# A change to a kernel

A Trainium2 kernel in raw Bass. Each change is traced through the code before it is run; then its result is given, and at the end why.

## The inputs

From the reference program:

~~~python
kernel_name = 'mk_adaln_d2_jaxref_r8_9ad184'
~~~

The reference program's inputs, by name, type and shape:

~~~text
L0_attn_x: float32 [8, 512, 128]
L0_ffn_shared_w1: float32 [512, 128]
L0_ffn_shared_b1: float32 [512]
L0_ffn_shared_w2: float32 [128, 512]
L0_ffn_shared_b2: float32 [128]
L0_ffn_router_w: float32 [8, 128]
L0_ffn_router_b: float32 [8]
L0_ffn_spec_w1: float32 [8, 512, 128]
L0_ffn_spec_b1: float32 [8, 512]
L0_ffn_spec_w2: float32 [8, 128, 512]
L0_ffn_spec_b2: float32 [8, 128]
L0_c: float32 [8, 128]
L0_wmod: float32 [128, 768]
L1_attn_W_qkv: float32 [16, 128, 24]
L1_attn_W_out: float32 [16, 8, 128]
L1_ffn_wf: float32 [128, 128]
L1_ffn_uf: float32 [128, 128]
L1_ffn_bf: float32 [128]
L1_ffn_wi: float32 [128, 128]
L1_ffn_ui: float32 [128, 128]
L1_ffn_bi: float32 [128]
L1_ffn_wc: float32 [128, 128]
L1_ffn_uc: float32 [128, 128]
L1_ffn_bc: float32 [128]
L1_ffn_wo: float32 [128, 128]
L1_ffn_uo: float32 [128, 128]
L1_ffn_bo: float32 [128]
L1_ffn_in_c: float32 [128]
L1_c: float32 [8, 128]
L1_wmod: float32 [128, 768]
~~~

## The kernel

This version passes the check below. Parts that the changes do not touch are left out, as marked.

~~~python
from contextlib import ExitStack
import numpy as np
import concourse.bass as bass
from concourse import mybir
F32 = mybir.dt.float32
F32R = mybir.dt.float32r
BF16 = mybir.dt.bfloat16
ALU = mybir.AluOpType
ACT = mybir.ActivationFunctionType
AX_X = mybir.AxisListType.X
P = 128
NB = 8
S = 512
D = 128
NT = S // P
NE = 9
NR = NE - 1
FF = 512
NC = FF // P
NU = NE * NC
VCH = (3,)
LAG = 3
RING = 6
NH = 16
HD = D // NH
LN_EPS = 1e-5
SIM_EPS = 1e-8
TINY = 1e-37
BIG = 1e30
NPART = 3
KROWS = NPART * NPART * HD
KMAX = KROWS + NPART
VW = 32
FG = 4
MAX_UNITS = [(0, (0, 1, 2, 3)), (1, (0, 1)), (1, (2, 3))] + [(t, (n,)) for t in (2, 3) for n in range(4)]
NM = NH // 4 * len(MAX_UNITS)
UNITS = [u for n in (0, 2) for u in (((n, 0, 0),), ((n, 1, 0), (n, 3, 3 * P)), ((n + 1, 0, 0),),
                                     ((n + 1, 1, 0), (n + 1, 3, 3 * P)), ((n, 2, 0), (n + 1, 2, 2 * P)))]
# ... lines 39 to 46 stand in the diff
A_TH, A_HT, A_COMB, A_RBC, A_EXP, A_OT = 5, 7, 10, 13, 19, 25
P_RSTD1, P_NORM, P_RSTD2 = 1, 8, 28
Y_AT = 8
def wait_low(eng, s, b, i):
    e, c = divmod(i, NC)
    mine = [j for j in range(NC) if (j in VCH) == (c in VCH)]
    eng.wait_ge(s["glv" if c in VCH else "gl"], NE * len(mine) * b + len(mine) * e + mine.index(c) + 1)
class Chain:
    def __init__(self, eng, sem, per, start=0):
        self.eng, self.sem, self.per, self.start = eng, sem, per, start
        self.base, self.n = start, 0
    def batch(self, b):
        assert self.n in (0, self.per), (self.n, self.per)
        self.base, self.n = self.start + b * self.per, 0
    def did(self, ins):
        ins.then_inc(self.sem, 1)
        self.n += 1
    def wait(self):
        self.eng.wait_ge(self.sem, self.base + self.n)
def layer0(nc, ins, X, modT, dram, out, stop):
    modrow_d, comb_d = dram("modrow_d", [NB, 4 * D]), dram("comb_d", [NR, S])
    with ExitStack() as ctx:
        def sb(name, shape, dt=F32):
            return ctx.enter_context(nc.sbuf_tensor(name, shape, dt))
        def sem(name):
            return ctx.enter_context(nc.semaphore("a_" + name))
        ident, ones, rank = sb("ident", [P, P]), sb("ones", [P, P]), sb("rank", [P, NR])
        w1h, w1l = sb("w1h", [P, NE, FF], F32R), sb("w1l", [P, NE, FF], F32R)
        w2h, w2l = sb("w2h", [P, NE, NC, D], F32R), sb("w2l", [P, NE, NC, D], F32R)
        b1, b2 = sb("b1", [P, NE, NC]), sb("b2", [P, NE])
        rw, rb = sb("rw", [P, NR]), sb("rb", [P, NR])
        cT, silu = sb("cT", [P, 2, NB]), sb("silu", [P, 2, NB])
        wmod = sb("wmod", [P, 2, 6, D])
        gmag = sb("gmag", [P, 2, NB])
        modrow, rmag = sb("modrow", [NB, 4, D]), sb("rmag", [NB, 2, D])
        BC = sb("BC", [P, NB, 4, D])
        half, eps, tiny = sb("half", [P, NT]), sb("eps", [P, NT]), sb("tiny", [P, NT])
        xs, x1 = sb("xs", [P, NT, D]), sb("x1", [P, NT, D])
        stats, mv, rstd = sb("stats", [P, NT, 6]), sb("mv", [P, NT, 2]), sb("rstd", [P, NT])
        n_tok, h_tok = sb("n_tok", [P, NT, D]), sb("h_tok", [P, NT, D])
        hT, rbc, oT = sb("hT", [P, S]), sb("rbc", [P, S]), sb("oT", [P, S])
# ... lines 88 to 104 left out
        PS = ctx.enter_context(nc.psum_tensor("PS", [P, 8, 512], F32))
        AUX = PS[:, 0, :]
# ... lines 107 to 123 left out
        def _(sp):
# ... lines 125 to 143 left out
            def share_weights(b):
# ... lines 145 to 147 left out
                if isinstance(b, int) and b == 0:
                    sp.wait_ge(s["wlo"], NE)
                for part, lo, hi in (("wb1", 0, 2), ("wb2", 2, NR)):
                    sp.dma_start(WB[:, lo:hi, :].rearrange("p e n -> p (e n)"),
                                 comb_d[lo:hi].rearrange("(o e) n -> o (e n)", o=1).broadcast_to([P, (hi - lo) * S])
                                 ).then_inc(s[part], 16)
# ... lines 154 to 166 left out
        def _(pool):
# ... lines 168 to 208 left out
            def pair(b, after=True):
                for i in range(NU):
                    low_part(b, i)
                    if after:
# ... lines 213 to 226 left out
        def _(act):
            act.wait_ge(s["early"], EARLY)
            act.activation(silu[:, :, :], cT[:, :, :], ACT.Tanh, scale=0.5).then_inc(s["tanhc"], 1)
            def copy_hT(b):
                act.wait_ge(s["hT_ps"], b + 1)
                act.copy(hT[:, :], AUX).then_inc(s["hT"], 1)
# ... lines 233 to 235 left out
            def copy_norms(b):
                act.wait_ge(s["rbc_ps"], b + 1)
                act.copy(rbc[:, :], AUX).then_inc(s["rbc"], 1)
# ... lines 239 to 242 left out
            def copy_oT(b):
                act.wait_ge(s["oT_ps"], b + 1)
                act.copy(oT[:, :], AUX).then_inc(s["oT"], 1)
# ... lines 246 to 251 left out
            def gelu(b, i):
                e, c = divmod(i, NC)
                act.wait_ge(s["mm1"], NU * b + i + 1)
                if not (isinstance(b, int) and b == 0 and i < RING):
# ... lines 256 to 270 left out
            def pair(b, after=True):
                for i in range(NU):
# ... lines 273 to 277 left out
                    if after:
# ... lines 279 to 291 left out
        def _(pe):
# ... lines 293 to 309 left out
            def dots(b, j):
# ... lines 311 to 313 left out
                if j == 0 and not (isinstance(b, int) and b == 0):
# ... lines 315 to 322 left out
            def attend(b, j):
                pe.wait_ge(s["E"], NT * b + j + 1)
                i = pe.matmul(AUX, h_tok[:, j, :], R[:, j, :], start=(j == 0), stop=(j == NT - 1))
# ... lines 326 to 347 left out
            def first_product(b, i):
# ... lines 349 to 351 left out
                if isinstance(b, int) and b == 0 and c == 0:
                    pe.wait_ge(s["wlo"], e + 1)
                if not (isinstance(b, int) and b == 0 and i < 3):
                    pe.wait_ge(s["g"], NU * b + i - 2)
                cols = slice(c * P, (c + 1) * P)
# ... lines 357 to 359 left out
            def second_product(b, i):
                e, c = divmod(i, NC)
                wait_low(pe, s, b, i)
                if c == 0 and not (isinstance(b, int) and b == 0 and e < 2):
# ... lines 364 to 378 left out
            def pair(b, before=True, after=True):
                for i in range(NU):
# ... lines 381 to 387 left out
                    if before and i == T_Z:
                        transpose_z(b - 1)
                    if after:
# ... lines 391 to 394 left out
                        if T_DOTS <= i < T_DOTS + NT:
                            if before and i == T_DOTS + 1:
# ... lines 397 to 408 left out
            pair(0, before=False)
            with pe.Fori(1, NB - 1) as b:
                pair(b)
            pair(NB - 1, after=False)
            transpose_z(NB - 1)
        @block.vector
        def _(dve):
# ... lines 416 to 449 left out
            def statistics(src):
                for t in range(NT):
                    dve.bn_stats(stats[:, t, :], src[:, t, :])
                dve.drain()
                for t in range(NT):
                    i = dve.bn_aggr(mv[:, t, :], stats[:, t, :])
                i.then_inc(s["stat"], 1)
# ... lines 457 to 463 left out
            def start_tokens(b):
                ch.batch(b)
                dve.wait_ge(s["x_in"], 16 * b + 16)
                statistics(xs)
# ... lines 468 to 487 left out
            def attention_out(b):
# ... lines 489 to 501 left out
                statistics(x1)
# ... lines 503 to 505 left out
            def second_modulation(b):
                dve.wait_ge(s["h2_ps"], b + 1)
                dve.tensor_scalar(h2T[:, :], AUX, modT[:, 0, 4, bass.ds(b, 1)], modT[:, 0, 3, bass.ds(b, 1)], ALU.mult,
                                  ALU.add).then_inc(s["h2T"], 1)
            def split_h2(b):
                dve.wait_ge(s["h2T"], b + 1)
                if not (isinstance(b, int) and b == 0):
# ... lines 513 to 553 left out
            def high_part(b, i):
                dve.wait_ge(s["g"], NU * b + i + 1)
                if not (isinstance(b, int) and b == 0 and i < RING):
# ... lines 557 to 562 left out
            def expert_out(b, e):
                dve.wait_ge(s["mm2"], NU * b + NC * (e + 1))
                if e == 0:
                    if not (isinstance(b, int) and b == 0):
# ... lines 567 to 592 left out
            def pair(b, before=True, after=True):
                for i in range(NU):
# ... lines 595 to 601 left out
                    if before and i == V_Z:
                        finish(b - 1)
                    if after:
# ... lines 605 to 624 left out
                if after:
                    split_h2(b + 1)
                expert_out(b, NE - 1)
            pair(0, before=False)
            with dve.Fori(1, NB - 1) as b:
                pair(b)
            pair(NB - 1, after=False)
            finish(NB - 1)
def layer1(nc, ins, out, X, modT, dram, stop):
    q_d, k_d = dram("q_d", [NPART, HD, NH, S], BF16), dram("k_d", [NPART, NPART, HD, NH, S], BF16)
    mx_d, o_d = dram("mx_d", [NPART, NH * S], BF16), dram("o_d", [2, P, S])
    with ExitStack() as ctx:
        def sb(name, shape, dt=F32):
            return ctx.enter_context(nc.sbuf_tensor(name, shape, dt))
        def sem(name):
            return ctx.enter_context(nc.semaphore("b_" + name))
        eye, one, maskf = sb("eye", [P, P]), sb("one", [P, 1]), sb("maskf", [P, 2, P])
        eye16, mask16, maskT16 = sb("eye16", [P, P], BF16), sb("mask16", [P, P], BF16), sb("maskT16", [P, P], BF16)
        ones16 = sb("ones16", [NPART, S], BF16)
        wq, wout = sb("wq", [P, 3, D]), sb("wout", [P, D])
        wsum, yscale = sb("wsum", [P, 1]), sb("yscale", [P, NB])
        gw, gbias, gbh = sb("gw", [P, 8, D]), sb("gbias", [P, 5]), sb("gbh", [P, 2])
        half, eps = sb("halfb", [P, NT]), sb("epsb", [P, NT])
        stat3, mv3, rstd3 = sb("stat3", [P, NT, 6]), sb("mv3", [P, NT, 2]), sb("rstd3", [P, NT])
        n3 = sb("n3", [P, NT, D])
        h3 = sb("h3", [P, S])
        qf, kf, left = sb("qf", [P, S]), sb("kf", [P, S]), sb("left", [P, S])
        q3, k3 = sb("q3", [P, NPART, S], BF16), sb("k3", [P, NPART, S], BF16)
        QST, KST = sb("QST", [KMAX, 2, NH, S], BF16), sb("KST", [KMAX, 2, NH, S], BF16)
        VA = sb("VA", [P, 2, NT, NH, VW])
        nm = sb("nm", [P, 2, NH, NT])
        nmT, nleft = sb("nmT", [NH * NT, P]), sb("nleft", [NH * NT, P])
        nm3 = sb("nm3", [NH * NT, NPART, P], BF16)
        W = sb("W", [P, 2, UG, S])
        OT = sb("OT", [P, 2, S])
        Z, rz, zT = sb("Z", [P, HD + 1, S // HD]), sb("rz", [P, S // HD]), sb("zT", [P, S])
        stat4, mv4, rstd4 = sb("stat4", [P, NT, 6]), sb("mv4", [P, NT, 2]), sb("rstd4", [P, NT])
        n4 = sb("n4", [P, NT, D])
        h4 = sb("h4", [P, S])
        gates, cst = sb("gates", [P, 3, S]), sb("cst", [P, S])
        keep, new = sb("keep", [P, S]), sb("new", [P, S])
        XO, cu = sb("XO", [P, NB, S]), sb("cu", [P, S])
        PS = ctx.enter_context(nc.psum_tensor("PB", [P, 8, S], F32))
# ... lines 668 to 674 stand in the diff
        block = ctx.enter_context(nc.Block())
        loads = [(eye[:, :], ins["ident"]), (wout[:, :], ins["wout"]),
                 (wq[:, :, :], ins["wq"]), (maskf[:, :, :], ins["mask"]), (gw[:, :, :], ins["gw"]),
                 (gbias[:, :], ins["gbias"])]
        LOADS = 16 * len(loads)
        def bodies(eng, body):
            body(0, 0, False, True, True)
            with eng.Fori(0, (NB - 4) // 2) as r:
                for k in range(2):
                    body(2 * r + k + 1, (k + 1) % 2, True, True, True)
            body(NB - 3, (NB - 3) % 2, True, True, True)
            body(NB - 2, (NB - 2) % 2, True, True, False)
            body(NB - 1, (NB - 1) % 2, True, False, False)
        @block.sync
        def _(sp):
            for dst, src in loads:
                sp.dma_start(dst, src).then_inc(s["loads"], 16)
            sp.wait_ge(s["const"], 1)
            for par in range(2):
                sp.dma_start(KST[KROWS:KMAX, par, :, :],
# ... lines 695 to 716 stand in the diff
                sp.wait_ge(s["mxd"], 16 * b + 16)
                sp.dma_start(QST[KROWS:KMAX, par, :, :].rearrange("p n q -> p (n q)"), mx_d).then_inc(s["mxs"], 16)
            def keep_out(b, bank):
                sp.wait_ge(s[f"po{bank}"], b + 1)
                sp.dma_start(o_d[bank], OT[:, bank, :]).then_inc(s[f"od{bank}"], 16)
            def reshape_out(b, bank):
                sp.wait_ge(s[f"od{bank}"], 16 * b + 16)
                for n in (range(0, 12), range(12, NH))[bank]:
# ... lines 725 to 743 stand in the diff
            with sp.Fori(0, NB // FG) as r:
                for k in range(FG):
                    sp.wait_ge(s["fin"], FG * r + k + 1)
                    sp.dma_start(out[FG * r + k].rearrange("(t p) d -> p t d", p=P),
                                 X[:, FG * r + k, :, :]).then_inc(s["store"], 16)
            sp.wait_ge(s["store"], 16 * NB)
        @block.gpsimd
        def _(pool):
            pool.memset(half[:, :], -0.5)
            pool.memset(eps[:, :], LN_EPS)
            pool.memset(one[:, :], 1.0)
            pool.memset(nm[:, :, :, :], 0.0)
            pool.memset(ones16[:, :], 1.0).then_inc(s["const"], 1)
            pool.memset(VA[:, :, :, :, :], 0.0).then_inc(s["zero"], 1)
            pool.wait_ge(s["zero"], 1)
            for j in range(4):
                c = (j % 3) * (HD + 1) + HD
                i = pool.memset(VA[:, :, :, 4 * j:4 * j + 4, c:c + 1].rearrange("p a k n o -> p (a k) (n o)"), 1.0)
            i.then_inc(s["zero"], 1)
            ch = Chain(pool, s["pool_b"], 1)
            ch4 = Chain(pool, s["dve_p"], 1)
            def inverse_root(ch, dst, src, ready):
                ch.did(pool.tensor_tensor(dst, src, eps[:, :], ALU.add))
                ch.wait()
                pool.tensor_tensor(dst, dst, half[:, :], ALU.pow).then_inc(ready, 1)
            def rstd_third(b):
                ch.batch(b)
                pool.wait_ge(s["st3"], b + 1)
                inverse_root(ch, rstd3[:, :], mv3[:, :, 1], s["rs3"])
            def rstd_fourth(b):
                ch4.batch(b)
                pool.wait_ge(s["st4"], b + 1)
                inverse_root(ch4, rstd4[:, :], mv4[:, :, 1], s["rs4"])
            pool.wait_ge(s["const"], 1)
            rstd_third(0)
            rstd_third(1)
            def body(b, par, before, after, ahead):
                if before:
                    rstd_fourth(b - 1)
                if ahead:
                    rstd_third(b + 2)
            bodies(pool, body)
            rstd_fourth(NB - 1)
        @block.scalar
        def _(act):
            act.wait_ge(s["loads"], LOADS)
            def copy_q(b):
                act.wait_ge(s["q_ps"], b + 1)
                act.activation(qf[:, :], AUX, ACT.Copy, scale=float(HD) ** -0.5).then_inc(s["qf"], 1)
            def copy_k(b):
                act.wait_ge(s["k_ps"], b + 1)
                act.copy(kf[:, :], AUX).then_inc(s["kf"], 1)
            def exps(b, v):
                j = v // UG
                act.wait_ge(s["sT"], NV * b + v + 1)
                if v % UG == 0 and not (isinstance(b, int) and b == 0 and j < 2):
                    act.wait_ge(s["pv"], 4 * b + j - 1)
                act.activation(W[:, j % 2, v % UG, :], PS[:, 3 + v % 3, :], ACT.Exp).then_inc(s["w"], 1)
            def copy_out(b, bank):
                act.wait_ge(s["pv"], 4 * b + 3 + bank)
                act.copy(OT[:, bank, :], PS[:, OUT[bank], :]).then_inc(s[f"po{bank}"], 1)
            def gate(b, k):
                act.wait_ge(s["g_ps"], 4 * b + k + 1)
                if k == 3:
                    act.activation(XO[:, b, :], AUX, ACT.Identity, bias=gbias[:, 3:4]).then_inc(s["xo"], 1)
                    return
                act.activation(gates[:, k, :], AUX, ACT.Tanh, bias=gbh[:, k:k + 1] if k < 2 else gbias[:, 2:3],
                               scale=0.5 if k < 2 else 1.0).then_inc(s["gate"], 1)
            for b in range(2):
                copy_q(b)
                copy_k(b)
            def body(b, par, before, after, ahead):
                for v in range(NV):
                    exps(b, v)
                    if before and v in GATES:
                        gate(b - 1, GATES.index(v))
                    if ahead and v == C_Q:
                        copy_q(b + 2)
                    if ahead and v == C_K:
                        copy_k(b + 2)
                    if v == C_OUT:
                        copy_out(b, 0)
                copy_out(b, 1)
            bodies(act, body)
            for k in range(4):
                gate(NB - 1, k)
            act.wait_ge(s["cu_ps"], 1)
            act.copy(cu[:, :], PS[:, 4, :]).then_inc(s["cu"], 1)
            with act.Fori(0, NB // FG) as r:
                for k in range(FG):
                    act.wait_ge(s["pre"], FG * r + k + 1)
                    act.activation(W[:, 0, k, :], W[:, 0, k, :], ACT.Tanh).then_inc(s["th"], 1)
        @block.tensor
        def _(pe):
            pe.wait_ge(s["loads"], LOADS)
            pe.wait_ge(s["const"], 1)
            pe.matmul(PS[:, 0, 0:1], wout[:, :], one[:, :], start=True, stop=True).then_inc(s["wsum"], 1)
            def tiles(v):
                return v[:, :].rearrange("p (t q) -> p t q", t=NT)
            def transposes(bank, src, ready):
                for t in range(NT):
                    i = pe.transpose(bank[:, t * P:(t + 1) * P], src[:, t, :], eye[:, :])
                i.then_inc(ready, 1)
# ... lines 847 to 853 stand in the diff
                pe.matmul(AUX, wq[:, 0, :], h3[:, :], start=True, stop=True).then_inc(s["q_ps"], 1)
            def project_k(b):
                pe.wait_ge(s["qf"], b + 1)
                pe.matmul(AUX, wq[:, 1, :], h3[:, :], start=True, stop=True).then_inc(s["k_ps"], 1)
            def project_v(b):
                if isinstance(b, int) and b == 0:
                    pe.wait_ge(s["kf"], 1)
                else:
                    pe.wait_ge(s["nmT"], b)
                for t in range(NT):
                    i = pe.matmul(AUX[:, t * P:(t + 1) * P], h3[:, t * P:(t + 1) * P], wq[:, 2, :], start=True, stop=True)
                i.then_inc(s["v_ps"], 1)
# ... lines 866 to 872 stand in the diff
                for i, n in enumerate(heads):
                    n += 4 * g4
                    c0 = i * cols
                    bank = PS[:, 1 + u % 2, :]
                    pe.matmul(bank[:, c0:c0 + cols], QST[0:KROWS, par, n, t * P:(t + 1) * P], KST[0:KROWS, par, n, 0:cols],
                              start=True, stop=False)
                    last = pe.matmul(bank[:, c0 + t * P:c0 + cols], eye16[:, :], mask16[:, :], start=False, stop=True)
                last.then_inc(s["sc"], 1)
            def transpose_maxima(b):
                pe.wait_ge(s["mx"], NM * b + NM)
                pe.transpose(PS[:, 0, 0:P], nm[:, :, :, :].rearrange("p a n t -> p (a n t)"), eye[:, :]).then_inc(s["nm_ps"], 1)
            def scores(b, par, v):
                if v == 0:
                    pe.wait_ge(s["mxs"], 16 * b + 16)
                    if not (isinstance(b, int) and b == 0):
                        pe.wait_ge(s["w"], NV * b)
                elif v >= 3:
                    pe.wait_ge(s["w"], NV * b + v - 2)
                for n, k, c0 in UNITS[v % UG]:
                    n += 4 * (v // UG)
                    bank, cols = PS[:, 3 + v % 3, :], (NT - k) * P
                    pe.matmul(bank[:, c0:c0 + cols], KST[:, par, n, k * P:(k + 1) * P], QST[:, par, n, k * P:S],
                              start=True, stop=False)
                    last = pe.matmul(bank[:, c0:c0 + P], eye16[:, :], maskT16[:, :], start=False, stop=True)
                last.then_inc(s["sT"], 1)
            def values(b, par, j):
                pe.wait_ge(s["w"], NV * b + UG * (j + 1))
                if j in (0, 3) and not (isinstance(b, int) and b == 0):
                    pe.wait_ge(s[f"po{j // 3}"], b)
                if j == 0:
                    pe.wait_ge(s["va"], b + 1)
                for k in range(NT):
                    for quad in range(4):
                        u, c0 = WHERE[quad, k]
                        last = pe.matmul(PS[32 * quad:32 * quad + 32, OUT[j // 3], k * P:S], VA[:, par, k, 4 * j + quad, :],
                                         W[:, j % 2, u, c0:c0 + (NT - k) * P], start=(k == 0 and j in (0, 3)),
                                         stop=(k == NT - 1 and j >= 2))
                last.then_inc(s["pv"], 1)
            def transpose_out(b):
                pe.wait_ge(s["zT"], b + 1)
                transposes(AUX, tiles(zT), s["x3_ps"])
            def transpose_fourth(b):
                pe.wait_ge(s["n4"], b + 1)
                transposes(AUX, n4, s["h4_ps"])
            def gate_sums(b, k):
                if k == 0:
                    pe.wait_ge(s["h4"], b + 1)
                    pe.wait_ge(s["c"], b + 1)
                else:
                    pe.wait_ge(s["gate"], 3 * b + k)
                i = pe.matmul(AUX, gw[:, 2 * k, :], h4[:, :], start=True, stop=(k == 3))
                if k < 3:
                    i = pe.matmul(AUX, gw[:, 2 * k + 1, :], cst[:, :], start=False, stop=True)
                i.then_inc(s["g_ps"], 1)
            pe.wait_ge(s["eyes"], 1)
            transpose_third(0)
            project_q(0)
            project_k(0)
            project_v(0)
            pe.wait_ge(s["onesrow"], 32)
            transpose_third(1)
            project_q(1)
            project_k(1)
            for u in range(NM):
                row_scores(0, 0, u)
            pe.wait_ge(s["kf"], 2)
            transpose_maxima(0)
            def body(b, par, before, after, ahead):
                for v in range(NV):
                    scores(b, par, v)
                    if v >= UG and (v - C_LAG) % UG == UG - 1:
# ... lines 944 to 967 stand in the diff
            transpose_fourth(NB - 1)
            for k in range(4):
                gate_sums(NB - 1, k)
            pe.wait_ge(s["c"], NB + 1)
            pe.matmul(PS[:, 4, :], gw[:, 7, :], cst[:, :], start=True, stop=True).then_inc(s["cu_ps"], 1)
            with pe.Fori(0, NB // FG) as r:
                for k in range(FG):
                    pe.wait_ge(s["hg"], FG * r + k + 1)
                    transposes(PS[:, k, :], W[:, 0, k, :].rearrange("p (t q) -> p t q", t=NT), s["f_ps"])
        @block.vector
        def _(dve):
            dve.wait_ge(s["loads"], LOADS)
            dve.tensor_copy(eye16[:, :], eye[:, :])
            dve.tensor_copy(mask16[:, :], maskf[:, 0, :])
            dve.tensor_copy(maskT16[:, :], maskf[:, 1, :])
            dve.tensor_scalar(gbh[:, :], gbias[:, 0:2], 0.5, None, ALU.mult).then_inc(s["eyes"], 1)
            dve.memset(cst[:, :], 0.0)
            dve.wait_ge(s["wsum"], 1)
            dve.tensor_copy(wsum[:, :], PS[:, 0, 0:1])
            dve.drain()
            dve.tensor_scalar(yscale[:, :], modT[:, 1, 2, :], wsum[:, 0:1], None, ALU.mult)
            dve.tensor_scalar(cst[:, :], cst[:, :], gbias[:, 4:5], None, ALU.add).then_inc(s["c"], 1)
            fr, mx = Chain(dve, s["dve_f"], 6), Chain(dve, s["dve_m"], 3)
            rec = Chain(dve, s["dve_t"], 3)
            def statistics(b, stats, mv, ready):
                for t in range(NT):
                    dve.bn_stats(stats[:, t, :], X[:, b, t, :])
                dve.drain()
                for t in range(NT):
                    i = dve.bn_aggr(mv[:, t, :], stats[:, t, :])
                i.then_inc(ready, 1)
            def normalize(b, dst, mv, rstd, ready):
                for t in range(NT):
                    i = dve.tensor_scalar(dst[:, t, :], X[:, b, t, :], mv[:, t, 0:1], rstd[:, t:t + 1],
                                          ALU.subtract, ALU.mult)
                i.then_inc(ready, 1)
            def split(ch, parts, src, left, ready):
                ch.did(dve.tensor_copy(parts[:, 0, :], src))
                ch.wait()
                ch.did(dve.tensor_tensor(left, src, parts[:, 0, :], ALU.subtract))
                ch.wait()
# ... lines 1009 to 1011 left out
            def normalize_third(b):
                dve.wait_ge(s["rs3"], b + 1)
                dve.wait_ge(s["st3"], b + 1)
                normalize(b, n3, mv3, rstd3, s["n3"])
            def modulate(b, dst, bank, k, come, ready):
                dve.wait_ge(come, b + 1)
                dve.tensor_scalar(dst[:, :], bank, modT[:, 1, k + 1, bass.ds(b, 1)], modT[:, 1, k, bass.ds(b, 1)],
                                  ALU.mult, ALU.add).then_inc(ready, 1)
            def split_q(b):
                fr.batch(b)
                dve.wait_ge(s["qf"], b + 1)
                if not (isinstance(b, int) and b == 0):
                    dve.wait_ge(s["qd"], 16 * b)
                split(fr, q3, qf[:, :], left[:, :], s["q3"])
            def split_k(b):
                dve.wait_ge(s["kf"], b + 1)
                if not (isinstance(b, int) and b == 0):
                    dve.wait_ge(s["kd"], 48 * b)
                dve.wait_ge(s["q3"], b + 1)
                split(fr, k3, kf[:, :], left[:, :], s["k3"])
            def place_values(b, par):
                dve.wait_ge(s["v_ps"], b + 1)
                v_ps = AUX.rearrange("p (k n h) -> p k n h", k=NT, h=HD)
                for j in range(4):
                    c = (j % 3) * (HD + 1)
                    i = dve.tensor_copy(VA[:, par, :, 4 * j:4 * j + 4, c:c + HD], v_ps[:, :, 4 * j:4 * j + 4, :])
                i.then_inc(s["va"], 1)
            def maxima(b, u):
                g4, (t, heads) = u // len(MAX_UNITS), MAX_UNITS[u % len(MAX_UNITS)]
                dve.wait_ge(s["sc"], NM * b + u + 1)
                n0, k, cols = 4 * g4 + heads[0], len(heads), (t + 1) * P
                dve.tensor_reduce(nm[:, 0, n0:n0 + k, t], PS[:, 1 + u % 2, 0:k * cols].rearrange("p (k q) -> p k q", k=k),
                                  AX_X, ALU.max, negate=True).then_inc(s["mx"], 1)
            def split_maxima(b):
                dve.wait_ge(s["nm_ps"], b + 1)
                dve.tensor_copy(nmT[:, :], PS[0:NH * NT, 0, 0:P]).then_inc(s["nmT"], 1)
                mx.batch(b)
                dve.wait_ge(s["nmT"], b + 1)
                split(mx, nm3, nmT[:, :], nleft[:, :], s["nm3"])
            def scale_out(b):
                dve.wait_ge(s["z"], 16 * NH * b + 16 * NH)
                dve.reciprocal(rz[:, :], Z[:, HD, :])
                dve.drain()
                dve.scalar_tensor_tensor(out=zT[:, :].rearrange("p (r h) -> p h r", h=HD), in0=Z[:, 0:HD, :],
                                         scalar=yscale[:, bass.ds(b, 1)],
                                         in1=rz[:, :].unsqueeze(1).broadcast_to([P, HD, S // HD]),
                                         op0=ALU.mult, op1=ALU.mult).then_inc(s["zT"], 1)
            def add_attention(b):
                dve.wait_ge(s["x3_ps"], b + 1)
                dve.tensor_tensor(X[:, b, :, :], X[:, b, :, :], AUX.rearrange("p (t d) -> p t d", t=NT),
                                  ALU.add).then_inc(s["x3"], 1)
                dve.drain()
                statistics(b, stat4, mv4, s["st4"])
            def normalize_fourth(b):
                dve.wait_ge(s["rs4"], b + 1)
                dve.wait_ge(s["st4"], b + 1)
                normalize(b, n4, mv4, rstd4, s["n4"])
            def recur(b):
                rec.batch(b)
                dve.wait_ge(s["gate"], 3 * b + 3)
                dve.wait_ge(s["g_ps"], 4 * b + 3)
                rec.did(dve.scalar_tensor_tensor(out=keep[:, :], in0=gates[:, 0, :], scalar=1.0, in1=cst[:, :], op0=ALU.add, op1=ALU.mult))
                rec.did(dve.scalar_tensor_tensor(out=new[:, :], in0=gates[:, 1, :], scalar=1.0, in1=gates[:, 2, :], op0=ALU.add, op1=ALU.mult))
                rec.wait()
                rec.did(dve.tensor_tensor(keep[:, :], keep[:, :], new[:, :], ALU.add))
# ... lines 1077 to 1083 stand in the diff
                split_k(b)
            statistics(0, stat3, mv3, s["st3"])
            normalize_third(0)
            project(0)
            dve.wait_ge(s["zero"], 2)
            place_values(0, 0)
            statistics(1, stat3, mv3, s["st3"])
            normalize_third(1)
            project(1)
            for u in range(NM):
# ... lines 1094 to 1113 stand in the diff
                        modulate(b + 2, h3, AUX, 0, s["h3_ps"], s["h3"])
                    if ahead and u == met(C_Q):
# ... lines 1116 to 1121 stand in the diff
            scale_out(NB - 1)
            add_attention(NB - 1)
            normalize_fourth(NB - 1)
            modulate(NB - 1, h4, AUX, 3, s["h4_ps"], s["h4"])
            recur(NB - 1)
            dve.wait_ge(s["cu"], 1)
            dve.wait_ge(s["xo"], NB)
            with dve.Fori(0, NB // FG) as r:
                for k in range(FG):
                    b = FG * r + k
                    dve.tensor_tensor(W[:, 0, k, :], XO[:, b, :], cu[:, :], ALU.add).then_inc(s["pre"], 1)
                for k in range(FG):
                    b = FG * r + k
                    dve.wait_ge(s["th"], b + 1)
                    dve.tensor_scalar(W[:, 0, k, :], W[:, 0, k, :], modT[:, 1, 5, bass.ds(b, 1)], None,
                                      ALU.mult).then_inc(s["hg"], 1)
                for k in range(FG):
                    b = FG * r + k
                    dve.wait_ge(s["f_ps"], b + 1)
                    dve.tensor_tensor(X[:, b, :, :], X[:, b, :, :], PS[:, k, :].rearrange("p (t d) -> p t d", t=NT),
                                      ALU.add).then_inc(s["fin"], 1)
def build(nc, ins, out, stop=None):
    with ExitStack() as ctx:
        X = ctx.enter_context(nc.sbuf_tensor("X", [P, NB, NT, D], F32))
        modT = ctx.enter_context(nc.sbuf_tensor("modT", [P, 2, 6, NB], F32))
        def dram(name, shape, dt=F32):
            return nc.dram_tensor(name, shape, dt, kind="Internal").ap()
        layer0(nc, ins, X, modT, dram, out, stop)
        if stop != "A":
            layer1(nc, ins, out, X, modT, dram, stop)
def host_layout(v):
    a = {k: np.asarray(x) for k, x in v.items()}
    w1 = np.concatenate([a["L0_ffn_shared_w1"][None], a["L0_ffn_spec_w1"]])
    w2 = np.concatenate([a["L0_ffn_shared_w2"][None], a["L0_ffn_spec_w2"]])
    b1 = np.concatenate([a["L0_ffn_shared_b1"][None], a["L0_ffn_spec_b1"]])
    b2 = np.concatenate([a["L0_ffn_shared_b2"][None], a["L0_ffn_spec_b2"]])
    wqkv = a["L1_attn_W_qkv"].reshape(NH, D, 3, HD)
    return {
        "x": a["L0_attn_x"],
        "cT": np.stack([a["L0_c"].T, a["L1_c"].T], 1),
        "wmod": np.stack([a["L0_wmod"], a["L1_wmod"]], 1).reshape(D, 2, 6, D),
# ... lines 1163 to 1168 left out
        "wq": np.stack([wqkv[:, :, 0].transpose(1, 2, 0).reshape(D, NH * HD), wqkv[:, :, 1].transpose(1, 2, 0).reshape(D, NH * HD),
                        wqkv[:, :, 2].transpose(1, 0, 2).reshape(D, NH * HD)], 1),
        "wout": a["L1_attn_W_out"].reshape(NH * HD, D),
        "gw": np.stack([a["L1_ffn_" + n].T for n in ("wf", "uf", "wi", "ui", "wc", "uc", "wo", "uo")], 1),
        "gbias": np.stack([a["L1_ffn_" + n] for n in ("bf", "bi", "bc", "bo", "in_c")], 1),
        "mask": np.stack([np.triu(np.full((P, P), -1e10, np.float32), 1), np.tril(np.full((P, P), -1e10, np.float32), -1)], 1),
# ... lines 1175 to 1191 left out
~~~

## The check

Each version is built for the chip and then run in the instruction-level simulator with its race detector on. The run must end, and the outputs must be finite and agree with the reference within bounds. A version can fail by a data race, a semaphore race, a deadlock, NaN or inf, wrong values, a read of memory that it has not written, or a refusal by the build. The simulator fills memory that was never written with NaN and refuses most reads of bytes that still belong to an earlier tile.

## Change 1, to the kernel above

~~~diff
--- before.py
+++ after.py
@@ -39,8 +39,11 @@
 WHERE = {(n, k): (u, c) for u, pieces in enumerate(UNITS) for n, k, c in pieces}
 UG = len(UNITS)
 NV = NH // 4 * UG
-C_LAG, C_V, C_X3, C_H4, C_G0, C_G1, C_G2, C_G3, C_MAX, C_H3, C_Q, C_K, C_NM, C_OUT = 2, 1, 8, 12, 14, 16, 18, 20, 11, 24, 26, 28, 33, 33
-D_ST3, D_N3, D_GAP = 4, 16, 3
+def issued(v):
+    return min(max(v - C_MAX + 1, 0) * NM // C_SPAN, NM)
+C_LAG, C_V, C_H3, C_Q, C_K, C_X3, C_H4, C_G0, C_G1, C_G2, C_G3, C_OUT, C_NM = 2, 1, 3, 5, 7, 13, 17, 19, 20, 22, 23, 33, 36
+C_MAX, C_SPAN = 1, 35
+D_N3, D_Z, D_N4, D_GAP = 1, 11, 18, 1
 T_ROUTER, T_H, T_Z, T_COMB, T_NORM, T_DOTS, T_ATT, T_O, T_N = 0, 6, 5, 9, 12, 13, 21, 26, 31
 V_START, V_ROUTE1, V_TOK, V_ROUTE2, V_ROUTE3, V_Z, V_DIAG, V_R, V_SIM, V_OUT, V_TOK2, V_MOD = (
     0, 1, 4, 3, 7, 6, 10, 14, 15, 26, 29, 32)
@@ -668,7 +671,7 @@
         AUX = PS[:, 0, :]
         OUT = (6, 7)
         GATES = (C_G0, C_G1, C_G2, C_G3)
-        names = ("loads wsum const eyes zero onesrow st3 rs3 n3 h3_ps h3 q_ps qf k_ps kf q3 k3 qd kd qst v_ps va sc mx nm_ps"
+        names = ("loads wsum const eyes zero onesrow st3 rs3 n3 h3_ps h3 q_ps qf k_ps kf q3 k3 qd kd qst0 qst1 v_ps va sc mx nm_ps"
                  " nmT nm3 mxd mxs sT w pv po0 po1 od0 od1 z zT x3_ps x3 st4 rs4 n4 h4_ps h4 g_ps gate xo c cu_ps cu pre th hg"
                  " f_ps fin store pool_b dve_p dve_f dve_m dve_t").split()
         s = {n: sem(n) for n in names}
@@ -695,22 +698,23 @@
                              ones16[:, :].unsqueeze(1).broadcast_to([NPART, NH, S])).then_inc(s["onesrow"], 16)
             def keep_parts(b):
                 if not (isinstance(b, int) and b == 0):
-                    sp.wait_ge(s["qst"], 64 * b)
+                    sp.wait_ge(s["qst1"], 64 * b)
                 sp.wait_ge(s["q3"], b + 1)
                 sp.dma_start(q_d.rearrange("s h n q -> (h n) s q"), q3[:, :, :]).then_inc(s["qd"], 16)
                 sp.wait_ge(s["k3"], b + 1)
                 for sq in range(NPART):
                     sp.dma_start(k_d[:, sq].rearrange("s h n q -> (h n) s q"), k3[:, :, :]).then_inc(s["kd"], 16)
-            def stack(b, par):
+            def stack(b, par, part):
+                heads = slice(part * NH // 2, (part + 1) * NH // 2)
                 if not (isinstance(b, int) and b < 2):
-                    sp.wait_ge(s["sT"], NV * (b - 1))
+                    sp.wait_ge(s["sT"], NV * (b - 2) + NV // 2 * (part + 1))
                 sp.wait_ge(s["qd"], 16 * b + 16)
                 for sk in range(NPART):
-                    sp.dma_start(QST[sk * NPART * HD:(sk + 1) * NPART * HD, par, :, :].rearrange("p n q -> p (n q)"),
-                                 q_d.rearrange("s h n q -> (s h) (n q)")).then_inc(s["qst"], 16)
+                    sp.dma_start(QST[sk * NPART * HD:(sk + 1) * NPART * HD, par, heads, :],
+                                 q_d[:, :, heads, :].rearrange("s h n q -> (s h) n q")).then_inc(s[f"qst{part}"], 16)
                 sp.wait_ge(s["kd"], 48 * b + 48)
-                sp.dma_start(KST[0:KROWS, par, :, :].rearrange("p n q -> p (n q)"),
-                             k_d.rearrange("k s h n q -> (k s h) (n q)")).then_inc(s["qst"], 16)
+                sp.dma_start(KST[0:KROWS, par, heads, :],
+                             k_d[:, :, :, heads, :].rearrange("k s h n q -> (k s h) n q")).then_inc(s[f"qst{part}"], 16)
             def share_maxima(b, par):
                 sp.wait_ge(s["nm3"], b + 1)
                 sp.dma_start(mx_d.rearrange("s (k q) -> k s q", q=P), nm3[:, :, :]).then_inc(s["mxd"], 16)
@@ -725,19 +729,21 @@
                     row = 32 * (n % 4) + (n // 4 % 3) * (HD + 1)
                     sp.dma_start(Z[n * HD:(n + 1) * HD, :, :],
                                  o_d[bank, row:row + HD + 1, :].rearrange("c (a r) -> a c r", a=HD)).then_inc(s["z"], 16)
-            keep_parts(0)
-            stack(0, 0)
-            keep_parts(1)
+            for b in range(2):
+                keep_parts(b)
+                for part in range(2):
+                    stack(b, b, part)
             share_maxima(0, 0)
             def body(b, par, before, after, ahead):
-                if after:
-                    stack(b + 1, 1 - par)
                 if ahead:
                     keep_parts(b + 2)
+                    stack(b + 2, par, 0)
                 keep_out(b, 0)
                 if after:
                     share_maxima(b + 1, 1 - par)
                 reshape_out(b, 0)
+                if ahead:
+                    stack(b + 2, par, 1)
                 keep_out(b, 1)
                 reshape_out(b, 1)
             bodies(sp, body)
@@ -847,7 +853,7 @@
             def transpose_third(b):
                 pe.wait_ge(s["n3"], b + 1)
                 if not (isinstance(b, int) and b == 0):
-                    pe.wait_ge(s["xo"], b - 2) if not (isinstance(b, int) and b <= 2) else pe.wait_ge(s["va"], 1)
+                    pe.wait_ge(s["va"], b)
                 transposes(AUX, n3, s["h3_ps"])
             def project_q(b):
                 pe.wait_ge(s["h3"], b + 1)
@@ -866,7 +872,9 @@
             def row_scores(b, par, u):
                 g4, (t, heads) = u // len(MAX_UNITS), MAX_UNITS[u % len(MAX_UNITS)]
                 if u == 0:
-                    pe.wait_ge(s["qst"], 64 * b + 64)
+                    pe.wait_ge(s["qst0"], 64 * b + 64)
+                if u == NM // 2:
+                    pe.wait_ge(s["qst1"], 64 * b + 64)
                 if u >= 2:
                     pe.wait_ge(s["mx"], NM * b + u - 1)
                 cols = (t + 1) * P
@@ -944,24 +952,25 @@
                         values(b, par, (v - C_LAG) // UG)
                     if after and v == C_V:
                         project_v(b + 1)
-                    if before and v == C_X3:
-                        transpose_out(b - 1)
-                    if before and v == C_H4:
-                        transpose_fourth(b - 1)
-                    if before and v in GATES:
-                        gate_sums(b - 1, GATES.index(v))
-                    if after and C_MAX <= v < C_MAX + NM // 2:
-                        for u in range(2 * (v - C_MAX), 2 * (v - C_MAX) + 2):
-                            row_scores(b + 1, 1 - par, u)
-                    if after and v == C_NM:
-                        pe.wait_ge(s["kf"], b + 3) if ahead else pe.wait_ge(s["xo"], b)
-                        transpose_maxima(b + 1)
                     if ahead and v == C_H3:
                         transpose_third(b + 2)
                     if ahead and v == C_Q:
                         project_q(b + 2)
                     if ahead and v == C_K:
                         project_k(b + 2)
+                    if before and v == C_X3:
+                        pe.wait_ge(s["kf"], b + 3) if ahead else pe.wait_ge(s["va"], NB)
+                        transpose_out(b - 1)
+                    if before and v == C_H4:
+                        transpose_fourth(b - 1)
+                    if before and v in GATES:
+                        gate_sums(b - 1, GATES.index(v))
+                    if after:
+                        for u in range(issued(v - 1), issued(v)):
+                            row_scores(b + 1, 1 - par, u)
+                    if after and v == C_NM:
+                        pe.wait_ge(s["xo"], b) if before else pe.wait_ge(s["kf"], 3)
+                        transpose_maxima(b + 1)
                 values(b, par, 3)
             bodies(pe, body)
             transpose_out(NB - 1)
@@ -1077,7 +1086,7 @@
                 rec.wait()
                 dve.tensor_scalar(cst[:, :], keep[:, :], 0.5, None, ALU.mult).then_inc(s["c"], 1)
             def met(v):
-                return min(2 * (v - C_MAX) + D_GAP, NM - 1)
+                return min(issued(v) - 1 + D_GAP, NM - 1)
             def project(b):
                 modulate(b, h3, AUX, 0, s["h3_ps"], s["h3"])
                 split_q(b)
@@ -1094,20 +1103,13 @@
                 maxima(0, u)
             split_maxima(0)
             def body(b, par, before, after, ahead):
-                if after:
-                    place_values(b + 1, 1 - par)
-                if before:
-                    scale_out(b - 1)
-                    add_attention(b - 1)
-                    normalize_fourth(b - 1)
-                    modulate(b - 1, h4, AUX, 3, s["h4_ps"], s["h4"])
+                if ahead:
+                    statistics(b + 2, stat3, mv3, s["st3"])
                 for u in range(NM):
                     if after:
                         maxima(b + 1, u)
-                    if before and u == met(C_G2):
-                        recur(b - 1)
-                    if ahead and u == D_ST3:
-                        statistics(b + 2, stat3, mv3, s["st3"])
+                    if after and u == met(C_V):
+                        place_values(b + 1, 1 - par)
                     if ahead and u == D_N3:
                         normalize_third(b + 2)
                     if ahead and u == met(C_H3):
@@ -1116,6 +1118,16 @@
                         split_q(b + 2)
                     if ahead and u == met(C_K):
                         split_k(b + 2)
+                    if before and u == D_Z:
+                        scale_out(b - 1)
+                    if before and u == met(C_X3):
+                        add_attention(b - 1)
+                    if before and u == D_N4:
+                        normalize_fourth(b - 1)
+                    if before and u == met(C_H4):
+                        modulate(b - 1, h4, AUX, 3, s["h4_ps"], s["h4"])
+                    if before and u == met(C_G2):
+                        recur(b - 1)
                 if after:
                     split_maxima(b + 1)
             bodies(dve, body)
~~~

### Trace

1. The diff, hunk by hunk.
 - Constants: `issued(v)` and `C_SPAN` are new, the `C_*` slots are re-placed, `D_ST3` goes, and `D_Z` and `D_N4` come; `D_N3` is 1.
 - Names: `qst` becomes `qst0 qst1`.
 - SP: `keep_parts` waits on `qst1`; `stack` takes a head half (`QST`, `KST`, `q_d`, `k_d`); the prologue stacks batches 0 and 1; the body stacks b+2.
 - PE `transpose_third`: the wait becomes `va >= b` (bank 0).
 - PE `row_scores`: waits on `qst0` at u=0 and on `qst1` at u=22.
 - PE body: AUX users are reordered, and row scores are spread by `issued`.
 - DVE `met`: uses `issued`.
 - DVE body: statistics come first; `place_values`, `scale_out`, `add_attention`, `normalize_fourth` and the h4 modulation move into the u loop.
 - Pool and ACT bodies are not edited.

2. Constants. `UNITS` has 5 entries for each of n=0 and n=2, so UG=10 and NV=40. `MAX_UNITS` has 1+2+8=11, so NM=44. `issued(v)` = min(v*44//35, 44): v=0 gives 0, v=1 gives 1, v=4 gives 5, v=13 gives 16, v=17 gives 21, v=35 gives 44. All 44 row scores are issued by v=35, and `C_NM`=36 follows. The counts agree. `C_NM` lies below NV=40, so `transpose_maxima` is reached.

3. AUX order on PE in body(b): `project_v(b+1)` at v=1, `transpose_third(b+2)` at 3, `project_q` at 5, `project_k` at 7, `transpose_out(b-1)` at 13, h4 at 17, gates at 19, 20, 22 and 23, maxima at 36. Is each earlier reader finished? `project_v(b+1)` waits `nmT >= b+1`, set by the bank 0 copy of `split_maxima(b)`. `transpose_third(b+2)` waits `va >= b+2`, set by `place_values(b+1)`. `project_q` waits `h3`, and `project_k` waits `qf`. `transpose_out` waits `kf >= b+3`, or `va >= NB` in body NB-2 (place_values(NB-1)) and body NB-1. `transpose_maxima` waits `xo >= b`, or `kf >= 3` in body 0. With the `mxs` wait of `scores` at v=0 in body NB-1, and the `n4`, `h4` and `gate` waits of the fourth stage, each bank 0 write in body(b) follows its reader.

4. `h3` for b+1 is read by `project_v(b+1)` and overwritten by the modulation of b+2, which follows `h3_ps` of b+2, issued after `va >= b+2`. That closes `h3`.

5. `stack(b+2, par, part)` overwrites half the heads of the slot that batch b uses. Its wait is `NV * (b' - 2) + 20 * (part + 1)` with b'=b+2, that is `sT >= 40b+20` or `40b+40`. Units 0..19 cover j=0,1, heads 0..7, which is part 0. The row scores of batch b ended in body b-1. The overwrite is ordered after its readers.

6. `q_d` and `k_d`: `keep_parts(b)` now waits `qst1` only, while part 0's DMAs count on `qst0`. Is part 0's read done before the rewrite? In the loop, for `keep_parts(b+2)`: PE at v=1 of body(b) waits `qst0 >= 64(b+2)` for `row_scores(b+1, ·, 0)`, and only at v=5 issues `project_q(b+2)`, which leads through `qf` to `q3`, which SP waits for. The loop is ordered.

7. In the prologue the chain is different: PE issues `project_q(1)` before `row_scores(0, 0, 0)`, so `q3 >= 2` carries no `qst0` wait. `keep_parts(1)` then rests on `qst1 >= 64` for the reads of `stack(0, 0, 0)`. The Trainium skill's DMA page says that completion is not FIFO per issuing engine, yet also that on one engine's queue a later descriptor's completion implies that an earlier one has finished reading, and that the semaphore write follows that engine's earlier writes. Both halves have slowest dimension 24 (Q) or 72 (K), so 12 engines each, the lowest-numbered ones. On the chip this is covered; whether the detector credits it is not shown. It remains a possible race, together with the `qst0 >= 64` wait that `stack(1, 1, 0)` could help meet.

8. DVE body against Pool. The old DVE body ran `scale_out`, `add_attention` and `normalize_fourth` of b-1 before the u loop, and statistics and `normalize_third(b+2)` inside it. Now `statistics(b + 2, ...)` is first, `if ahead and u == D_N3: normalize_third(b + 2)` fires at u=1, and `add_attention(b - 1)` fires at `met(C_X3)` = min(16-1+1, 43) = 16. Does Pool, which was not edited, still serve them in that order?

9. Pool body: `if before: rstd_fourth(b - 1)`, then `if ahead: rstd_third(b + 2)`. `rstd_fourth(b-1)` waits `st4 >= b`; `rstd_third(b+2)` raises `rs3` to b+3. Body 0 has before=False, so Pool runs `rstd_third(2)` after its prologue thirds 0 and 1: `rs3` reaches 3. DVE body 0 issues `statistics(2)`, then `normalize_third(2)` waits `rs3 >= 3`, which is met.

10. Body 1, the first trip of the `Fori` (r=0, k=0), has before, after and ahead all True. Pool enters `rstd_fourth(0)` and waits `st4 >= 1`. `st4` is raised only by `statistics(b, stat4, mv4, s["st4"])` inside `add_attention`. For batch 0 that call stands in DVE body 1 at u=16. DVE body 1 does `statistics(3)`, `maxima(2, 0)`, `maxima(2, 1)`, possibly `place_values(2)` at `met(1)`=1, and then `normalize_third(3)`, whose first line is `dve.wait_ge(s["rs3"], b + 1)`, that is `rs3 >= 4`. `rs3` stands at 3; the fourth increment is in Pool's `rstd_third(3)`, behind `rstd_fourth(0)`.

11. Can either wait be met otherwise? `rs3` is incremented only through `rstd_third`, whose calls are 0 and 1 in the prologue and b+2 per body. `st4` before batch 0's `add_attention` is 0. Waits sit in program order on both engines: the skill's PSUM page gives the VectorE and GpSimdE queues as strict FIFO, and a wait holds the stream behind it. DVE u=1 needs Pool's second statement; Pool's first needs DVE u=16. The circle has no other entry.

12. The rest stops with it: PE in body 1 comes to `transpose_third(3)` at v=3 and waits `n3 >= 4`, which `normalize_third(3)` never gives. ACT and SP run dry behind it.

13. `D_Z`=11 and `D_N4`=18 against `met(C_H4)`=21 and `met(C_X3)`=16 keep the fourth-stage order itself sound. The fault is only its place after the third stage's normalization, while Pool keeps the opposite order.

14. Weighing: the `q_d`/`k_d` and `qst0` point in the prologue is possible, and comes earlier, but queue order on the same 12 engines covers it on the chip. The cycle of `rs3` and `st4` in body 1 holds on every schedule. The forecast is that the run halts in body 1, with DVE waiting for `rs3 >= 4` and Pool for `st4 >= 1`.

Verdict before the run: it deadlocks (chance of passing: 3 in 100).

### Result

The version failed with a semaphore race.

~~~text
SemaphoreRace: SP (I-3449) increments semaphore 179:b_qst0 from 64 to 80 and is not ordered after PE (I-4791)'s wait for it >= 64, which can be met by SP (I-3430) (incremented it to 16), SP (I-3431) (incremented it to 32), SP (I-3432) (incremented it to 48), SP (I-3434) (incremented it to 64) and also by SP (I-3431) (incremented it to 32), SP (I-3432) (incremented it to 48), SP (I-3434) (incremented it to 64) and this update: on hardware the wait may pass after either.
~~~

## Trying a fix

Step 7 names the race: I-3449 is the first DMA of `stack(1, 1, 0)`, and `keep_parts(1)` waits for `qst1` only. `keep_parts` must wait for both halves. Steps 9 to 11 name the deadlock behind it, cured by serving Pool's third statistics before its fourth.

~~~diff
--- before.py
+++ after.py
@@ -699,5 +699,6 @@
             def keep_parts(b):
                 if not (isinstance(b, int) and b == 0):
-                    sp.wait_ge(s["qst1"], 64 * b)
+                    for part in range(2):
+                        sp.wait_ge(s[f"qst{part}"], 64 * b)
                 sp.wait_ge(s["q3"], b + 1)
                 sp.dma_start(q_d.rearrange("s h n q -> (h n) s q"), q3[:, :, :]).then_inc(s["qd"], 16)
@@ -785,8 +786,8 @@
             rstd_third(1)
             def body(b, par, before, after, ahead):
+                if ahead:
+                    rstd_third(b + 2)
                 if before:
                     rstd_fourth(b - 1)
-                if ahead:
-                    rstd_third(b + 2)
             bodies(pool, body)
             rstd_fourth(NB - 1)
~~~

SP's wait for `qst0 >= 64` orders the increment to 80 after the four that PE counted, and the reads of `q_d` and `k_d` before their rewrite. Pool then follows the vector body: `st3` first, `st4` at u=16. Both added waits count DMAs issued earlier, so no circle forms. The remaining risk is another order that the change dropped, most likely around `Z`, `o_d` or bank 0; the printed waits seem to cover these. Chance of passing: 83 in 100.

The patched version passed the check.

The pass confirms that each wait on `qst0` now counts settled increments, and that the Pool order with it lets the run end; neither hunk was tested alone, and the patched version was not run on a chip. It cures both faults and keeps the head halves. The forecast's "Both added waits" is wrong: only the `qst0` wait is new. A wait just before `stack(1, 1, 0)` is another place for the semaphore's order.

## Why change 1 failed

For a wait for at least a count, an uncounted increment is safe when it is ordered after the wait or after the increments that the wait counted. The old `keep_parts(1)` gave the second order: `qst >= 64` covered all four stacking DMAs. The split left that wait on one half.

The deadlock's rule is that two in-order streams must serve their mutual waits in a compatible order. Before the change `add_attention` of b-1 preceded `normalize_third` of b+2.

On a chip the race's effect is unclear: the Trainium skill's DMA page describes completion increments as strongly ordered writes, which suggests that part 1's full count covers part 0 where both use the same engines.

The trace in hindsight. Step 7 reached the pair: "the `qst0 >= 64` wait that `stack(1, 1, 0)` could help meet". Step 14 then put it below the deadlock because "queue order on the same 12 engines covers it on the chip". That let an argument about the chip decide a forecast about the check, although step 7 had left open whether the detector credits it. Two questions decide: does SP wait on anything that PE does after its `qst0` wait, or on the full `qst0` count itself? The printed prologue did neither, and it precedes body 1.

The cycle of steps 9 to 11 follows from the code, but no run shown reached it. The patched version does not have it, since Pool now calls `rstd_third(b + 2)` first. The `q_d` and `k_d` rewrites that steps 6 and 7 weighed now stand behind both halves' counts.

To carry over. When a change splits a semaphore or lets a second round of DMAs raise one earlier, check, in the prologue as well as in the loop, that the later increment is ordered, directly or through other engines, after the increments that the consumer's wait counts or after that wait itself. The issuing queue's own wait for the first round's full count on that same semaphore is one way. Do not count DMA queue order alone as that proof for this checker.
